# A change to a kernel

A Trainium2 kernel in raw Bass. Each change is traced through the code before it is run; then its result is given, and at the end why.

## The inputs

From the reference program:

~~~python
kernel_name = 'mk_seq_postln_d1_jaxref_r4_719219'
_drawn_inputs = setup_inputs
def setup_inputs(seed: int=0):
    np.random.seed(seed)
    _w = jnp.asarray
    def _L0_attn_setup():
        import jax, jax.numpy as jnp
        import numpy as np
        D_MODEL, D_STATE, DT_RANK = (256, 16, 64)
        B_SZ, T_LEN = (2, 512)
        key = jax.random.key(seed)
        k1, k2, k3, k4 = jax.random.split(key, 4)
        x = jax.random.normal(k1, (B_SZ, T_LEN, D_MODEL), dtype=jnp.float32)
        W_xproj = jax.random.normal(k2, (DT_RANK + 2 * D_STATE, D_MODEL), dtype=jnp.float32) / np.sqrt(D_MODEL)
        W_dt = 0.01 * jax.random.normal(k3, (D_MODEL, DT_RANK), dtype=jnp.float32)
        b_dt = jax.random.uniform(k4, (D_MODEL,), dtype=jnp.float32, minval=-np.log(D_STATE), maxval=np.log(D_STATE))
        A_log = jnp.log(jnp.arange(1, D_STATE + 1, dtype=jnp.float32))[None, :].repeat(D_MODEL, axis=0)
        Dp = jnp.ones((D_MODEL,), dtype=jnp.float32)
        return {'x': x, 'W_xproj': W_xproj, 'W_dt': W_dt, 'b_dt': b_dt, 'A_log': A_log, 'Dp': Dp}
    _L0_attn_in = _L0_attn_setup()
    def _L0_ffn_setup():
        import jax, jax.numpy as jnp
        import numpy as np
        DIM = 256
        HIDDEN = 768
        SCALE = 1.0 / 127.0
        def _dequant(w_int, dtype):
            return w_int.astype(dtype) * jnp.asarray(SCALE, dtype)
        key = jax.random.key(seed)
        k_x, k_g, k_u, k_d = jax.random.split(key, 4)
        x = jax.random.normal(k_x, (4, 512, DIM), dtype=jnp.float32)
        w_gate = jax.random.randint(k_g, (HIDDEN, DIM), -127, 128, dtype=jnp.int32)
        w_up = jax.random.randint(k_u, (HIDDEN, DIM), -127, 128, dtype=jnp.int32)
        w_down = jax.random.randint(k_d, (DIM, HIDDEN), -127, 128, dtype=jnp.int32)
        return {'x': x, 'w_gate': w_gate, 'w_up': w_up, 'w_down': w_down}
    _L0_ffn_in = _L0_ffn_setup()
    _d = {'L0_attn_x': _L0_attn_in['x'], 'L0_attn_W_xproj': _L0_attn_in['W_xproj'], 'L0_attn_W_dt': _L0_attn_in['W_dt'], 'L0_attn_b_dt': _L0_attn_in['b_dt'], 'L0_attn_A_log': _L0_attn_in['A_log'], 'L0_attn_Dp': _L0_attn_in['Dp'], 'L0_ffn_w_gate': _L0_ffn_in['w_gate'], 'L0_ffn_w_up': _L0_ffn_in['w_up'], 'L0_ffn_w_down': _L0_ffn_in['w_down']}
    _x0 = _d['L0_attn_x']
    _d['L0_attn_x'] = jax.random.normal(jax.random.fold_in(jax.random.key(seed), 1), (16, 1024, 256), dtype=_x0.dtype)
    del _x0
    return _d
def setup_inputs(seed=0):
    import zlib
    import numpy as np
    out = dict(_drawn_inputs(seed))
    spreads = {'L0_attn_Dp': (1.0, 0.2)}
    factors = {}
    for name, (base, spread) in spreads.items():
        noise = np.random.default_rng([zlib.crc32(name.encode()), seed]).standard_normal(out[name].shape)
        drawn = base * np.exp(spread * noise) if base else spread * noise
        out[name] = jnp.asarray(drawn.astype(out[name].dtype))
    for name, factor in factors.items():
        out[name] = (out[name] * factor).astype(out[name].dtype)
    return out
~~~

## The kernel

This version passes the check below. Parts that the changes do not touch are left out, as marked.

~~~python
from contextlib import ExitStack
import concourse.bass as bass
from concourse import mybir
P = 128
F32 = mybir.dt.float32
BF16 = mybir.dt.bfloat16
F16 = mybir.dt.float16
I32 = mybir.dt.int32
ALU = mybir.AluOpType
ACT = mybir.ActivationFunctionType
T = 512
EPS = 1e-5
QUANT = 127.0
X1_SCALE = 2.0 ** 11
POOL_STATES = (0, 1, 2, 3, 4, 5, 6, 7, 9, 10, 11, 13, 14)
UB_AHEAD = 3
C_LAG = 1
CARRY_LAG = 0
CARRY_ZONE = 2
POOL_LAG = 1
SUM_LAG = {True: 3, False: 2}
AT = {
    "weights": (7, 1), "x_transposed": (0, 3), "x_out": (0, 0), "project": (1, 4), "rank_out": (2, 2),
    "bc_out": (2, 0), "project_dt": (4, 0), "softplus_abs": (5, 1), "softplus_exp": (5, 2),
    "softplus_log": (5, 3), "dt_of": (7, 2), "u_of": (10, 0), "u_transposed0": (12, 0), "u_out0": (13, 3),
    "u_transposed1": (14, 3), "u_out1": (14, 1), "z_out": (2, 2), "stats1": (3, 2), "mean1": (4, 2),
    "norm_log": (5, 1), "norm_exp": (5, 2), "shifts": (6, 1), "norm1_0": (5, 3), "norm1_1": (6, 0),
    "norm1_2": (6, 1), "norm1_3": (6, 3), "x1_transposed": (8, 2), "x1_high": (8, 1), "x1_low": (8, 2),
    "gate0": (9, 3), "gate1": (9, 3), "gate2": (10, 1), "gate3": (10, 1), "gate4": (10, 2), "gate5": (10, 2),
    "silu0": (9, 0), "silu1": (9, 0), "silu2": (9, 2), "silu3": (9, 2), "silu4": (10, 0), "silu5": (10, 0),
    "exp_table": (10, 0), "up0": (10, 2), "up1": (10, 2), "up2": (11, 1), "up3": (11, 3), "up4": (12, 2),
    "up5": (13, 4), "hidden0": (11, 0), "hidden1": (11, 0), "hidden2": (12, 0), "hidden3": (13, 0),
    "hidden4": (14, 2), "hidden5": (15, 0), "skip0": (8, 0), "skip1": (7, 2), "down0": (0, 2), "down1": (1, 0),
    "down2": (1, 2), "down3": (1, 2), "down4": (3, 1), "down5": (3, 1), "down6": (3, 1), "down7": (3, 2),
    "residual0": (2, 1), "residual1": (4, 2), "stats2": (5, 0), "mean2": (5, 1), "norm2_0": (9, 1),
    "norm2_1": (13, 3), "norm2_2": (15, 1), "norm2_3": (15, 1), "bc_turned": (9, 2), "bc_cols": (9, 3),
}
K_STATES = (3, 6, 7, 10, 13, 14, 15)
K_AHEAD = 2
K_SLOTS = 2
LATE = 12
STORE_AT = 10
DA_LEAD = {3: 2, 6: 3, 7: 3, 10: 3, 13: 2, 14: 2}
UB_SLOTS = 3
H_SLOTS = 8
def mamba_ffn_block(nc, x, w_xproj, w_dt, b_dt, a_log, d_skip, w_gate, w_up, w_down, out):
    BATCH, SEQ, D = x.shape
    N = a_log.shape[1]
    R = w_dt.shape[1]
    HID = w_gate.shape[0]
    DH = D // P
    NH = HID // P
    TT = T // P
    CHUNKS = BATCH * SEQ // T
    BC = 2 * N
    assert DH == 2 and SEQ == 2 * T and CHUNKS >= 4 and N == 16 and NH == 6 and R == 64 and R + 2 * BC == P
    NP = len(POOL_STATES)
    ND = N - NP
    DVE_STATES = [s for s in range(N) if s not in POOL_STATES]
    NK = len(K_STATES)
    B_STATES = [s for s in range(N) if s not in K_STATES]
    NB = N - NK
    B_RUNS = [[s for s in B_STATES if sum(k < s for k in K_STATES) == r] for r in range(NK + 1)]
    B_RUNS = [run for run in B_RUNS if run]
    RUN_OF = {s: r for r, run in enumerate(B_RUNS) for s in run}
    NR = len(B_RUNS)
    assert N % H_SLOTS == 0 and B_STATES[:2] == [0, 1]
    assert all(sum(AT[f"skip{a}"]) > max(SUM_LAG.values()) for a in range(2))
    assert all(2 <= DA_LEAD[s] < s and s in K_STATES for s in DA_LEAD)
    da_at = [s - DA_LEAD.get(s, 1) for s in K_STATES]
    assert da_at == sorted(da_at)
    sum_at = {s: s + SUM_LAG[s in POOL_STATES] for s in range(N)}
    SUM_ORDER = sorted(range(N), key=lambda s: (sum_at[s], s))
# ... lines 74 to 77 left out
    with ExitStack() as ctx:
        def sb(name, shape, dt):
            return ctx.enter_context(nc.sbuf_tensor(name, shape, dt))
        def ps(name, shape):
            return ctx.enter_context(nc.psum_tensor(name, shape, F32))
        def sem(name):
            return ctx.enter_context(nc.semaphore(name))
# ... lines 85 to 97 left out
        x_in = sb("x_in", [P, TT, D], F32)
        x_t = sb("x_t", [P, 2, DH, T], F32)
        rank_t = sb("rank_t", [R + 1, T], F32)
        ROWS = slice(R, R + BC)
        bc_rows = sb("bc_rows", [P, T], F32)
        bc_t = sb("bc_t", [P, 2, TT, BC], F32)
        dt = sb("dt", [P, 2, DH, T], F32)
        u = sb("u", [P, 2, DH, T], F32)
        b_bc = sb("b_bc", [P, NB, T], F32)
# ... lines 107 to 127 left out
        bc_dram = nc.dram_tensor("bc_rows_dram", (2, BC, T), F32, kind="Internal").ap()
# ... lines 129 to 134 left out
        p_bc = p_o[:, :, :].rearrange("p a d -> p (a d)").rearrange("p (k n) -> p k n", n=P)
        p_m = ps("p_m", [P, 2, T])
        tail_hid = h[:, 0:NH // DH, :, :].rearrange("p s q t -> p (s q) t")
        tail_ps = [ps_[:, a, :] for ps_ in (p_m, p_da) for a in range(2)]
        p_m_flat = p_m[:, :, :].rearrange("p a t -> p (a t)")
        s_small_in = sem("s_small_in")
        s_proj_in = sem("s_proj_in")
# ... lines 142 to 152 left out
        s_skip1 = sem("s_skip1")
        s_skip_diag = sem("s_skip_diag")
        s_xt_ps = sem("s_xt_ps")
        s_xt = sem("s_xt")
        s_proj_ps = sem("s_proj_ps")
        s_bt_ps = sem("s_bt_ps")
        s_rank = sem("s_rank")
        s_bt = sem("s_bt")
        s_dt_ps = sem("s_dt_ps")
        s_sp_abs = sem("s_sp_abs")
        s_sp_exp = sem("s_sp_exp")
        s_sp_log = sem("s_sp_log")
        s_dt = sem("s_dt")
        s_u = sem("s_u")
        s_rows = sem("s_rows")
        s_rows_dram = sem("s_rows_dram")
        s_b = [sem(f"s_b{r}") for r in range(NR)]
        s_ut_ps = sem("s_ut_ps")
        s_ut = sem("s_ut")
        s_ubt = sem("s_ubt")
        s_ub_ps = sem("s_ub_ps")
        s_ub = sem("s_ub")
        s_ub_first = sem("s_ub_first")
        s_da = sem("s_da")
        s_da_k = [sem(f"s_da_k{q}") for q in range(DH)]
# ... lines 178 to 201 left out
        block = ctx.enter_context(nc.Block())
        def wait(eng, s, value):
            if value > 0:
                eng.wait_ge(s, value)
        waited = {}
        def first_wait(eng, s, value):
            first = value > waited.get((eng, s.name), 0)
            if first:
                waited[eng, s.name] = value
            return first
        def units(c, s):
            return N * c + (s + 1)
        def wait_hc(eng, c, s):
            if s in POOL_STATES:
                wait(eng, s_hc_pool, NP * c + (POOL_STATES.index(s) + 1))
            else:
                wait(eng, s_hc_dve, ND * c + (sum(q not in POOL_STATES for q in range(s)) + 1))
        C_WRAPPED = sum(s + C_LAG >= N for s in DVE_STATES)
        def c_after_norm(s):
            return (s + C_LAG) % N > AT["norm_exp"][0]
        def k_units(c, s):
            return NK * c + (K_STATES.index(s) + 1)
        def ub_slot(c, i):
            return (NB * c + i) % UB_SLOTS
        def k_slot(c, i):
            return (NK * c + i) % K_SLOTS
        def slot_freed(eng, states, c, i, slots):
            n = len(states) * c + i - slots
            if n >= 0:
                value = DH * units(n // len(states), states[n % len(states)])
                if first_wait(eng, s_scan, value):
                    eng.wait_ge(s_scan, value)
        def unit_at(c, s, k, par):
            if s + k < 0:
                return c - 1, s + k + N, 1 - par
            if s + k >= N:
                return c + 1, s + k - N, 1 - par
            return c, s + k, par
        def sums(c, s):
            return N * c + (SUM_ORDER.index(s) + 1)
        def over_chunks(eng, step, tail):
            step(0, 0, 0, True, True, False, False)
            step(1, 1, 0, True, True, True, False)
            for c in range(2, CHUNKS - 2):
                step(c, c % 2, c // 2, True, True, True, True)
            step(CHUNKS - 2, 0, CHUNKS // 2 - 1, True, True, True, True)
            step(CHUNKS - 1, 1, CHUNKS // 2 - 1, False, True, True, True)
            tail(CHUNKS - 1)
        def due_at(s, zone):
            return lambda job: AT[job] == (s, zone)
        SMALL_LOADS = 4
        WEIGHT_BATCHES = 2 * DH + 2
        @block.sync
        def _(sp):
# ... lines 256 to 269 left out
            for q in range(DH):
                sp.dma_start(w_rows[2 + q].bitcast(I32), w_down[q * P:(q + 1) * P, :]).then_inc(s_w_in, 16)
            wait(sp, s_xt_ps, 1)
            sp.dma_start(x_in[:, :, :], x_chunks[1]).then_inc(s_x_in, 16)
            def store(c):
                sp.wait_ge(s_out_ready, TT * (c + 2))
                sp.dma_start(out_chunks[c],
                             res_n[:, :, :]).then_inc(s_out, 16)
            def load(c):
                wait(sp, s_xt_ps, c)
                sp.dma_start(x_in[:, :, :],
                             x_chunks[c]).then_inc(s_x_in, 16)
            def rows_out(c, par):
                sp.wait_ge(s_rows, c + 1)
                sp.dma_start(bc_dram[par], bc_rows[ROWS, :]).then_inc(s_rows_dram, 16)
                sp.wait_ge(s_rows_dram, 16 * (c + 1))
            def broadcast_b(c, r, par):
                first, last = B_RUNS[r][0], B_RUNS[r][-1]
                i, n = B_STATES.index(first), last + 1 - first
                if c > 0:
                    wait(sp, s_ub, NB * (c - 1) + i + n)
                sp.dma_start(b_bc[:, i:i + n, :], bc_dram[par:par + 1, first:last + 1, :].broadcast_to(
                    [P, n, T])).then_inc(s_b[r], 16)
            def broadcast_c(c, s, par):
                i = POOL_STATES.index(s)
                if c > 0:
                    wait(sp, s_hc_pool, NP * (c - 1) + i + 1)
                sp.dma_start(c_bc[:, i:i + 1, :],
                             bc_dram[par:par + 1, N + s:N + s + 1, :].broadcast_to(
                                 [P, 1, T])).then_inc(s_c[i], 16)
            freed = [(run[-1] - UB_AHEAD + 1, 0, r) for r, run in enumerate(B_RUNS)]
            freed += [(s + POOL_LAG + 1, 1, s) for s in POOL_STATES]
            def broadcasts(c, par, first, last):
                for unit, kind, which in sorted(freed):
                    if first <= unit < last:
                        (broadcast_c if kind else broadcast_b)(c, which, par)
            rows_out(0, 0)
            broadcasts(0, 0, -N, LATE)
            def step(c, par, batch, nxt, core, prev, last):
                if core:
                    broadcasts(c, par, LATE, 2 * N)
                if nxt and c + 2 < CHUNKS:
                    load(c + 2)
                if nxt:
                    rows_out(c + 1, 1 - par)
                    broadcasts(c + 1, 1 - par, -N, STORE_AT)
                if last:
                    store(c - 2)
                if nxt:
                    broadcasts(c + 1, 1 - par, STORE_AT, LATE)
            def tail(c):
                store(c - 1)
                for a in range(2):
                    sp.wait_ge(s_out_ready, TT * (c + 1) + 2 * (a + 1))
                    sp.dma_start(out_chunks[c][:, 2 * a:2 * a + 2, :],
                                 res_n[:, 2 * a:2 * a + 2, :]).then_inc(s_out, 16)
            over_chunks(sp, step, tail)
            sp.wait_ge(s_out, 16 * (CHUNKS + 2))
        @block.gpsimd
        def _(pool):
            nc.gpsimd.memset(ident[:, :], 0.0).then_inc(s_fill, 1)
            pool.wait_ge(s_fill, 1)
            nc.gpsimd.affine_select(out=ident[:, :], in_=ident[:, :], compare_op=ALU.not_equal, fill=1.0,
                                    base=0, pattern=[[-1, P]], channel_multiplier=1).then_inc(s_const, 1)
            def u_of(c, par):
                if first_wait(pool, s_dt, c + 1):
                    pool.wait_ge(s_dt, c + 1)
                nc.gpsimd.tensor_tensor(u[:, par, :, :], dt[:, par, :, :], x_t[:, par, :, :],
                                        ALU.mult).then_inc(s_u, 1)
            def times_b(c, s, par):
                i = B_STATES.index(s)
                if first_wait(pool, s_u, c + 1):
                    pool.wait_ge(s_u, c + 1)
                if first_wait(pool, s_b[RUN_OF[s]], 16 * (c + 1)):
                    pool.wait_ge(s_b[RUN_OF[s]], 16 * (c + 1))
                slot_freed(pool, B_STATES, c, i, UB_SLOTS)
                nc.gpsimd.tensor_tensor(ub[:, ub_slot(c, i), :, :], u[:, par, :, :],
                                        b_bc[:, i:i + 1, :].broadcast_to([P, DH, T]),
                                        ALU.mult).then_inc(s_ub, 2 if c == 0 and i == 1 else 1)
            def times_c(c, s, par, batch):
                i = POOL_STATES.index(s)
                if par == 0:
                    pool.wait_ge(s_carry, units(batch, s))
                elif first_wait(pool, s_scan, 2 * units(c, s)):
                    pool.wait_ge(s_scan, 2 * units(c, s))
                pool.wait_ge(s_c[i], 16 * (c + 1))
                nc.gpsimd.tensor_tensor(h[:, s % H_SLOTS, :, :], h[:, s % H_SLOTS, :, :],
                                        c_bc[:, i:i + 1, :].broadcast_to([P, DH, T]),
                                        ALU.mult).then_inc(s_hc_pool, 1)
            for s in range(1, UB_AHEAD):
                if s in B_STATES:
                    times_b(0, s, 0)
            def step(c, par, batch, nxt, core, prev, last):
                for s in range(N):
                    ca, sa, pa = unit_at(c, s, UB_AHEAD, par)
                    for zone in range(2):
                        due = due_at(s, zone)
                        if nxt and due("u_of"):
                            u_of(c + 1, 1 - par)
                        if zone == 0:
                            if core and (sa >= UB_AHEAD or nxt) and sa in B_STATES:
                                times_b(ca, sa, pa)
                        elif core and s - POOL_LAG in POOL_STATES:
                            times_c(c, s - POOL_LAG, par, batch)
            def tail(c):
                pass
            over_chunks(pool, step, tail)
        @block.scalar
        def _(act):
            nc.scalar.preload_act_table_set("natural_log_exp_and_others")
            act.wait_ge(s_xt_ps, 1)
            nc.scalar.copy(x_t[:, 0, :, :], p_m[:, :, :]).then_inc(s_xt, 1)
            act.wait_ge(s_wt_ps, 1)
            w_proj_t = p_y[:, 0, 0:DH * (R + BC)].rearrange("p (q r) -> p q r", q=DH)
            nc.scalar.copy(wt_proj[:, :, :], w_proj_t).then_inc(s_wt, 1)
            nc.scalar.copy(wt_dt[0:R, :, :], p_y[0:R, 1, 0:DH * P].rearrange(
                "p (q r) -> p q r", q=DH)).then_inc(s_wt, 1)
            ffn_weights = ([wt_gate[:, q, :] for q in range(DH)] + [wt_up[:, q, :] for q in range(DH)]
                           + [wt_down[:, 3 * q:3 * q + 3, :].rearrange("p j d -> p (j d)") for q in range(2)])
            def weights_out(n):
                act.wait_ge(s_wt_ps, n + 2)
                nc.scalar.copy(ffn_weights[n], p_m_flat[:, 0:HID]).then_inc(s_wt, 1)
            def x_out(c, par):
                act.wait_ge(s_xt_ps, c + 1)
                nc.scalar.copy(x_t[:, par, :, :], p_m[:, :, :]).then_inc(s_xt, 1)
            def rank_out(c):
                act.wait_ge(s_proj_ps, c + 1)
                nc.scalar.copy(rank_t[0:R, :], p_m[0:R, 0, :]).then_inc(s_rank, 1)
            def bc_out(c):
                act.wait_ge(s_proj_ps, c + 1)
                if first_wait(act, s_rows_dram, 16 * c):
                    act.wait_ge(s_rows_dram, 16 * c)
                wait(act, s_ones, 4)
                if first_wait(act, s_bt_ps, c):
                    act.wait_ge(s_bt_ps, c)
                nc.scalar.copy(bc_rows[ROWS, :], p_m[ROWS, 0, :]).then_inc(s_rows, 1)
            def bc_cols(c, par):
                act.wait_ge(s_bt_ps, c + 1)
                if first_wait(act, s_c_ps, ND * (c - 1)):
                    act.wait_ge(s_c_ps, ND * (c - 1))
                if first_wait(act, s_ubt, TT * NK * (c - 1)):
                    act.wait_ge(s_ubt, TT * NK * (c - 1))
                nc.scalar.copy(bc_t[:, par, :, :], p_bc[:, :, ROWS]).then_inc(s_bt, 1)
            def softplus_abs(c, par):
                act.wait_ge(s_dt_ps, c + 1)
                nc.scalar.activation(dt[:, par, :, :], p_m[:, :, :], ACT.Abs).then_inc(s_sp_abs, 1)
            def softplus_exp(c, par):
                act.wait_ge(s_sp_abs, c + 1)
                nc.scalar.activation(dt[:, par, :, :], dt[:, par, :, :], ACT.Exp, scale=-1.0).then_inc(s_sp_exp, 1)
            def softplus_log(c, par):
                act.wait_ge(s_sp_exp, c + 1)
                nc.scalar.activation(dt[:, par, :, :], dt[:, par, :, :], ACT.Ln, bias=1.0).then_inc(s_sp_log, 1)
            def carry(c, s):
                if first_wait(act, s_scan, 2 * units(c, s)):
                    act.wait_ge(s_scan, 2 * units(c, s))
                nc.scalar.copy(h_carry[:, s, :], h[:, s % H_SLOTS, :, T - 1]).then_inc(s_carry, 1)
            def decay(c, s, par, q):
                if first_wait(act, s_dt, c + 1):
                    act.wait_ge(s_dt, c + 1)
                if s in K_STATES:
                    i = K_STATES.index(s)
                    slot_freed(act, K_STATES, c, i, K_SLOTS)
                    da, done = da_k[:, k_slot(c, i), q, :], s_da_k[q]
                else:
                    if first_wait(act, s_scan, 2 * units(c, s) - 2 + q - 1):
                        act.wait_ge(s_scan, 2 * units(c, s) - 2 + q - 1)
                    da, done = p_da[:, q, :], s_da
                nc.scalar.activation(da, dt[:, par, q, :], ACT.Exp, scale=neg_a[:, q, s:s + 1]).then_inc(done, 1)
            def u_out(c, a):
                act.wait_ge(s_ut_ps, 2 * c + a + 1)
                if first_wait(act, s_ubt, TT * NK * c):
                    act.wait_ge(s_ubt, TT * NK * c)
                nc.scalar.copy(u_t[:, 2 * a:2 * a + 2, :], p_o[:, :, :]).then_inc(s_ut, 1)
            def times_b(c, s, par, half):
                i = K_STATES.index(s)
                if half == 0:
                    if first_wait(act, s_bt, c + 1):
                        act.wait_ge(s_bt, c + 1)
                    if first_wait(act, s_ut, 2 * (c + 1)):
                        act.wait_ge(s_ut, 2 * (c + 1))
                    if first_wait(act, s_ub_ps, DH * (k_units(c, s) - K_SLOTS)):
                        act.wait_ge(s_ub_ps, DH * (k_units(c, s) - K_SLOTS))
                for k in range(2 * half, 2 * half + 2):
                    nc.scalar.activation(ub_t[:, k_slot(c, i), k, :], u_t[:, k, :], ACT.Identity,
                                         scale=bc_t[:, par, k, s:s + 1]).then_inc(s_ubt, 1)
            def z_out(c):
                act.wait_ge(s_y, N * (c + 1))
                nc.scalar.copy(z[:, :, :], p_y_tok).then_inc(s_z, 1)
            def norm1(c, k, x1=x1):
                if first_wait(act, s_ln, c + 1):
                    act.wait_ge(s_ln, c + 1)
                if x1 is not x_in:
                    if first_wait(act, s_res, 2 * (c - 1) + k // 2 + 1):
                        act.wait_ge(s_res, 2 * (c - 1) + k // 2 + 1)
                nc.scalar.activation(x1[:, k, :], z[:, k, :], ACT.Identity, bias=shift[:, 0, k:k + 1],
                                     scale=rstd[:, 0, k:k + 1]).then_inc(s_x1, 1)
            def x1_high(c):
                act.wait_ge(s_x1t_ps, c + 1)
                nc.scalar.mul(x1_t[:, 0, :, :], p_m[:, :, :], X1_SCALE).then_inc(s_x1_hi, 1)
            def silu(c, j, bank=None, hid=hid):
                act.wait_ge(s_gate_ps, NH * c + (j + 1))
                nc.scalar.activation(hid[:, j, :], p_m[:, j % 2, :] if bank is None else bank, ACT.Silu,
                                     scale=1.0 / (QUANT * X1_SCALE)).then_inc(s_silu, 1)
            def exp_table():
                nc.scalar.preload_act_table_set("natural_log_exp_and_others")
            def norm_log(call, c1, c2, k=slice(0, 2), tiles=slice(0, TT)):
                wait(act, s_mean[0], c1)
                wait(act, s_mean[1], c2)
                nc.scalar.activation(log_var[:, k, tiles], mean_var[:, k, tiles, 1], ACT.Ln,
                                     bias=eps[:, :]).then_inc(s_log_var, 1)
            def norm_exp(call, k=slice(0, 2), tiles=slice(0, TT)):
                act.wait_ge(s_log_var, call)
                if call < CHUNKS:
                    used = ND * call + sum(not c_after_norm(s) for s in DVE_STATES) - C_WRAPPED
                else:
                    used = ND * CHUNKS
                if first_wait(act, s_hc_dve, used):
                    act.wait_ge(s_hc_dve, used)
                nc.scalar.activation(rstd[:, k, tiles], log_var[:, k, tiles], ACT.Exp, scale=-0.5)
                nc.scalar.activation(p_rstd[:, k, tiles], log_var[:, k, tiles], ACT.Exp,
                                     scale=-0.5).then_inc(s_rstd, 1)
            def norm2(c, call, k, halves=2):
                if first_wait(act, s_ln, call):
                    act.wait_ge(s_ln, call)
                if first_wait(act, s_res, 2 * c + halves):
                    act.wait_ge(s_res, 2 * c + halves)
                if k == 0:
                    act.wait_ge(s_out, 16 * (c + 1))
                nc.scalar.activation(res_n[:, k, :], res[:, k, :], ACT.Identity, bias=shift[:, 1, k:k + 1],
                                     scale=rstd[:, 1, k:k + 1]).then_inc(s_out_ready, 1)
# ... lines 500 to 504 left out
            softplus_exp(0, 0)
            softplus_log(0, 0)
            act.wait_ge(s_neg_a, 1)
            act.wait_ge(s_skip1, 1)
# ... lines 509 to 516 left out
            def step(c, par, batch, nxt, core, prev, last):
                for s in range(N):
                    for zone in range(4):
                        due = due_at(s, zone)
                        if prev and due("z_out"):
                            z_out(c - 1)
# ... lines 523 to 527 left out
                            bc_out(c + 1)
                        if nxt and due("bc_cols"):
                            bc_cols(c + 1, 1 - par)
                        for a in range(2):
                            if nxt and due(f"u_out{a}"):
                                u_out(c + 1, a)
                        if nxt and due("softplus_abs"):
                            softplus_abs(c + 1, 1 - par)
                        if nxt and due("softplus_exp"):
                            softplus_exp(c + 1, 1 - par)
                        if nxt and due("softplus_log"):
                            softplus_log(c + 1, 1 - par)
                        if (prev or last) and due("norm_log"):
                            norm_log(c, c if prev else 0, c - 1 if last else 0)
                        if (prev or last) and due("norm_exp"):
                            norm_exp(c)
                        for k in range(TT):
                            if prev and due(f"norm1_{k}"):
                                norm1(c - 1, k)
                        if prev and due("x1_high"):
                            x1_high(c - 1)
                        for j in range(NH):
                            if prev and due(f"silu{j}"):
                                silu(c - 1, j)
                        if prev and due("exp_table"):
                            exp_table()
                        for k in range(TT):
                            if last and due(f"norm2_{k}"):
                                norm2(c - 2, c, k)
                        if nxt and not prev and zone == 0 and s - AT["weights"][0] - 1 in range(WEIGHT_BATCHES):
                            weights_out(s - AT["weights"][0] - 1)
                        if zone % 2 == 0:
                            ck, sk, pk = unit_at(c, s, K_AHEAD, par)
                            if core and (sk >= K_AHEAD or nxt) and sk in K_STATES:
                                times_b(ck, sk, pk, zone // 2)
                        else:
                            for ahead in sorted({1, *DA_LEAD.values()}):
                                ce, se, pe_ = unit_at(c, s, ahead, par)
                                if DA_LEAD.get(se, 1) == ahead and core and (se >= ahead or nxt):
                                    decay(ce, se, pe_, zone // 2)
                        if zone == CARRY_ZONE:
                            cq, sq, pq = unit_at(c, s, -CARRY_LAG, par)
                            if pq == 0 and (core if s >= CARRY_LAG else prev):
# ... lines 571 to 590 left out
            over_chunks(act, step, tail)
        @block.vector
        def _(dve):
            nc.vector.memset(rank_t[R:R + 1, :], 1.0).then_inc(s_ones, 1)
            nc.vector.memset(mean_var[:, 1, :, :], 1.0).then_inc(s_ones, 1)
            nc.vector.memset(eps[:, :], EPS).then_inc(s_ones, 1)
            nc.vector.memset(bc_rows[:, :], 0.0).then_inc(s_ones, 1)
            dve.wait_ge(s_a_exp, 1)
            nc.vector.tensor_scalar_mul(neg_a[:, :, :], neg_a[:, :, :], -1.0).then_inc(s_neg_a, 1)
            nc.vector.tensor_scalar_add(skip1[:, :], skip_raw[:, :], 1.0).then_inc(s_skip1, 1)
            def weights_to_float():
                dve.wait_ge(s_w_in, 16 * len(w_rows))
                for rows in w_rows:
                    nc.vector.tensor_copy(rows, rows.bitcast(I32)).then_inc(s_wfloat, 1)
            def dt_of(c, par):
                dve.wait_ge(s_sp_log, c + 1)
                nc.vector.scalar_tensor_tensor(dt[:, par, :, :], p_m[:, :, :], 0.0, dt[:, par, :, :],
                                               ALU.max, ALU.add).then_inc(s_dt, 1)
            def scan(c, s, par, batch, q):
                if s in K_STATES:
                    dve.wait_ge(s_ub_ps, DH * (k_units(c, s) - 1) + q + 1)
                    dve.wait_ge(s_da_k[q], k_units(c, s))
                    da, dbx = da_k[:, k_slot(c, K_STATES.index(s)), q, :], p_da[:, q, :]
                else:
                    i = B_STATES.index(s)
                    dve.wait_ge(s_da, DH * (NB * c + i) + q + 1)
                    if c == 0 and s == 0:
                        dve.wait_ge(s_ub_first, 1)
                    elif q == 0:
                        dve.wait_ge(s_ub, NB * c + (i + 1))
                    da, dbx = p_da[:, q, :], ub[:, ub_slot(c, i), q, :]
                if q == 0:
                    ch, sh, _ = unit_at(c, s, -H_SLOTS, par)
                    if ch >= 0:
                        if first_wait(dve, s_y, sums(ch, sh)):
                            dve.wait_ge(s_y, sums(ch, sh))
                if par == 0:
                    initial = 0.0
                else:
                    initial = h_carry[:, s, q:q + 1]
                    if q == 0:
                        dve.wait_ge(s_carry, units(batch, s))
                nc.vector.tensor_tensor_scan(h[:, s % H_SLOTS, q, :], da, dbx, initial, ALU.mult, ALU.add).then_inc(s_scan, 1)
            def times_c(c, s, par, batch):
                i = DVE_STATES.index(s)
                dve.wait_ge(s_c_ps, ND * c + (i + 1))
                if par == 0:
                    dve.wait_ge(s_carry, units(batch, s))
                elif first_wait(dve, s_scan, 2 * units(c, s)):
                    dve.wait_ge(s_scan, 2 * units(c, s))
                nc.vector.tensor_tensor(h[:, s % H_SLOTS, :, :], h[:, s % H_SLOTS, :, :],
                                        p_c[:, :, :].broadcast_to([P, DH, T]),
                                        ALU.mult).then_inc(s_hc_dve, 1)
            def norm_stats(k, src, tiles=range(TT)):
                for t in tiles:
                    nc.vector.bn_stats(stats[:, k, t, :], src[:, t, :]).then_inc(s_stats[k], 1)
            def norm_mean(k, tiles=range(TT)):
                for t in tiles:
                    ins = nc.vector.bn_aggr(mean_var[:, k, t, :], stats[:, k, t, :])
                ins.then_inc(s_mean[k], 1)
            def shifts(call, k=slice(0, 2), tiles=slice(0, TT)):
                dve.wait_ge(s_rstd, call)
                nc.vector.scalar_tensor_tensor(shift[:, k, tiles], mean_var[:, k, tiles, 0], -1.0,
                                               p_rstd[:, k, tiles], ALU.mult, ALU.mult).then_inc(s_ln, 1)
            def x1_low(c):
                dve.wait_ge(s_x1_hi, c + 1)
                nc.vector.scalar_tensor_tensor(x1_t[:, 1, :, :], p_m[:, :, :], X1_SCALE, x1_t[:, 0, :, :],
                                               ALU.mult, ALU.subtract).then_inc(s_x1_lo, 1)
            def hidden(c, j, bank=None, hid=hid):
                dve.wait_ge(s_up_ps, NH * c + (j + 1))
                nc.vector.scalar_tensor_tensor(hid[:, j, :], p_m[:, j % 2, :] if bank is None else bank,
                                               1.0 / (QUANT * X1_SCALE), hid[:, j, :],
                                               ALU.mult, ALU.mult).then_inc(s_hid, 1)
            def residual(c, a, x1=x1):
                dve.wait_ge(s_o_ps, TT * c + 2 * (a + 1))
                dve.wait_ge(s_out_ready, TT * c + 2 * (a + 1))
                nc.vector.scalar_tensor_tensor(
                    res[:, 2 * a:2 * a + 2, :], p_o[:, :, :], 1.0 / QUANT,
                    x1[:, 2 * a:2 * a + 2, :], ALU.mult, ALU.add).then_inc(s_res, 1)
            weights_to_float()
            dt_of(0, 0)
            dve.wait_ge(s_dt, 1)
            dve.wait_ge(s_xt, 1)
            nc.vector.tensor_tensor(u[:, 0, :, :], dt[:, 0, :, :], x_t[:, 0, :, :], ALU.mult).then_inc(s_u, 1)
            dve.wait_ge(s_u, 1)
            dve.wait_ge(s_b[0], 16)
            nc.vector.tensor_tensor(ub[:, 0, :, :], u[:, 0, :, :], b_bc[:, 0:1, :].broadcast_to([P, DH, T]),
                                    ALU.mult).then_inc(s_ub_first, 1)
            def step(c, par, batch, nxt, core, prev, last):
                for s in range(N):
                    cb, sb_, pb = unit_at(c, s, -1, par)
                    last_unit = core and s > 0 or prev and s == 0
                    for zone in range(3):
                        due = due_at(s, zone)
                        if last:
                            for a in range(2):
                                if due(f"residual{a}"):
                                    residual(c - 2, a)
                        if prev and due("stats1"):
                            dve.wait_ge(s_z, c)
                            norm_stats(0, z)
                        if last and due("stats2"):
                            if first_wait(dve, s_res, 2 * (c - 1)):
                                dve.wait_ge(s_res, 2 * (c - 1))
                            norm_stats(1, res)
                        if nxt and due("dt_of"):
                            dt_of(c + 1, 1 - par)
                        if (prev or last) and due("shifts"):
                            shifts(c)
                        if prev and due("x1_low"):
                            x1_low(c - 1)
                        if prev and due("mean1"):
                            norm_mean(0)
                        if last and due("mean2"):
                            norm_mean(1)
                        for j in range(NH):
                            if prev and due(f"hidden{j}"):
                                hidden(c - 1, j)
                        if prev and AT["mean1"] == (s, zone + 1):
                            dve.wait_ge(s_stats[0], TT * c)
                        if last and AT["mean2"] == (s, zone + 1):
                            dve.wait_ge(s_stats[1], TT * (c - 1))
                        if zone == 0:
                            if core:
                                scan(c, s, par, batch, 0)
                        elif zone == 1:
                            if core:
                                scan(c, s, par, batch, 1)
# ... lines 719 to 749 left out
        def _(pe):
            pe.wait_ge(s_const, 1)
            pe.wait_ge(s_x_in, 16)
            for q in range(DH):
                for k in range(TT):
                    ins = nc.tensor.transpose(p_m[:, q, k * P:(k + 1) * P], x_in[:, k, q * P:(q + 1) * P], ident[:, :])
            ins.then_inc(s_xt_ps, 1)
            pe.wait_ge(s_proj_in, 16 * 2)
            for q in range(DH):
                nc.tensor.transpose(p_y[:, 0, q * (R + BC):(q + 1) * (R + BC)],
                                    w_xproj_rows[:, q * P:(q + 1) * P], ident[0:R + BC, 0:R + BC])
            for q in range(DH):
                ins = nc.tensor.transpose(p_y[0:R, 1, q * P:(q + 1) * P], w_dt_rows[:, q, :], ident[:, :])
            ins.then_inc(s_wt_ps, 1)
            def weights_transposed(n):
                if n == 0:
                    pe.wait_ge(s_wfloat, len(w_rows))
                    if first_wait(pe, s_dt, 2):
                        pe.wait_ge(s_dt, 2)
                else:
                    pe.wait_ge(s_wt, 2 + n)
                for b in range(NH):
                    if n < 2 * DH:
                        rows = w_rows[n // DH].rearrange("p (j d) -> p j d", d=D)
                        block = rows[:, b, (n % DH) * P:(n % DH + 1) * P]
                    else:
                        j = 3 * (n - 2 * DH) + b // DH
                        block = w_rows[2 + b % DH][:, j * P:(j + 1) * P]
                    ins = nc.tensor.transpose(p_m_flat[:, b * P:(b + 1) * P], block, ident[:, :])
                ins.then_inc(s_wt_ps, 1)
            def x_transposed(c):
                pe.wait_ge(s_x_in, 16 * (c + 1))
                if c < 2:
                    wait(pe, s_dt, c)
                elif c == 2:
                    pe.wait_ge(s_wt, 2 + WEIGHT_BATCHES)
                else:
                    wait(pe, s_hid, NH * (c - 2))
                for q in range(DH):
                    for k in range(TT):
                        ins = nc.tensor.transpose(p_m[:, q, k * P:(k + 1) * P],
                                                  x_in[:, k, q * P:(q + 1) * P], ident[:, :])
                ins.then_inc(s_xt_ps, 1)
            def project(c, par):
                pe.wait_ge(s_xt, c + 1)
                for q in range(DH):
                    ins = nc.tensor.matmul(p_m[0:R + BC, 0, :], wt_proj[:, q, :], x_t[:, par, q, :],
                                           start=(q == 0), stop=(q == DH - 1))
                ins.then_inc(s_proj_ps, 1)
            def project_dt(c):
                pe.wait_ge(s_rank, c + 1)
                if first_wait(pe, s_rows, c + 1):
                    pe.wait_ge(s_rows, c + 1)
                for q in range(DH):
                    ins = nc.tensor.matmul(p_m[:, q, :], wt_dt[:, q, :], rank_t[:, :], start=True, stop=True)
                ins.then_inc(s_dt_ps, 1)
            def u_transposed(c, par, a):
                if a == 0:
                    if first_wait(pe, s_u, c + 1):
                        pe.wait_ge(s_u, c + 1)
                    if first_wait(pe, s_bt, c + 1):
                        pe.wait_ge(s_bt, c + 1)
# ... lines 812 to 819 left out
            def ub_transposed(c, s, q):
                i = K_STATES.index(s)
                if q == 0:
                    pe.wait_ge(s_ubt, TT * k_units(c, s))
                if first_wait(pe, s_scan, 2 * units(c, s) - 2 + q - 1):
                    pe.wait_ge(s_scan, 2 * units(c, s) - 2 + q - 1)
                for k in range(TT):
                    ins = nc.tensor.transpose(p_da[:, q, k * P:(k + 1) * P],
                                              ub_t[:, k_slot(c, i), k, q * P:(q + 1) * P], ident[:, :])
                ins.then_inc(s_ub_ps, 1)
            def broadcast_c(c, s, par, normed=0):
                i = DVE_STATES.index(s)
                if normed and first_wait(pe, s_ln, normed):
                    pe.wait_ge(s_ln, normed)
                if first_wait(pe, s_bt, c + 1):
                    pe.wait_ge(s_bt, c + 1)
                if first_wait(pe, s_hc_dve, ND * c + i):
                    pe.wait_ge(s_hc_dve, ND * c + i)
                for k in range(TT):
                    ins = nc.tensor.transpose(p_c[:, 0, k * P:(k + 1) * P],
                                              bc_t[:, par, k, N + s:N + s + 1].broadcast_to([P, P]), ident[:, :])
                ins.then_inc(s_c_ps, 1)
            def bc_turned(c):
                if first_wait(pe, s_rows, c + 1):
                    pe.wait_ge(s_rows, c + 1)
                if first_wait(pe, s_res, 2 * (c - 2)):
                    pe.wait_ge(s_res, 2 * (c - 2))
                for k in range(TT):
                    ins = nc.tensor.transpose(p_bc[:, k, :], bc_rows[:, k * P:(k + 1) * P], ident[:, :])
                ins.then_inc(s_bt_ps, 1)
# ... lines 850 to 861 left out
                ins.then_inc(s_y, 1)
            def skip(c, par, a):
                for k in range(2 * a, 2 * a + 2):
                    for q in range(DH):
                        nc.tensor.matmul(p_y_tok[:, k, q * P:(q + 1) * P],
                                         x_t[:, par, q, k * P:(k + 1) * P], skip_diag[:, q, :],
                                         start=False, stop=False, skip_group_check=True)
            def x1_transposed(c, nxt, last, x1=x1):
                pe.wait_ge(s_x1, TT * (c + 1))
                if nxt:
                    if first_wait(pe, s_dt, c + 3):
                        pe.wait_ge(s_dt, c + 3)
                elif last:
                    wait(pe, s_hid, NH * c)
                for q in range(DH):
                    for k in range(TT):
                        ins = nc.tensor.transpose(p_m[:, q, k * P:(k + 1) * P],
                                                  x1[:, k, q * P:(q + 1) * P], ident[:, :])
                ins.then_inc(s_x1t_ps, 1)
            def gate(c, j):
                if first_wait(pe, s_x1_lo, c + 1):
                    pe.wait_ge(s_x1_lo, c + 1)
                if j >= 2:
                    pe.wait_ge(s_silu, NH * c + (j - 1))
                for n in range(2 * DH):
                    ins = nc.tensor.matmul(p_m[:, j % 2, :], wt_gate[:, n % DH, j * P:(j + 1) * P],
                                           x1_t[:, n // DH, n % DH, :],
                                           start=(n == 0), stop=(n == 2 * DH - 1))
                ins.then_inc(s_gate_ps, 1)
            def up(c, j):
                if j >= 2:
                    pe.wait_ge(s_hid, NH * c + (j - 1))
                else:
                    pe.wait_ge(s_silu, NH * c + (NH - 1 + j))
                for n in range(2 * DH):
                    ins = nc.tensor.matmul(p_m[:, j % 2, :], wt_up[:, n % DH, j * P:(j + 1) * P],
                                           x1_t[:, n // DH, n % DH, :],
                                           start=(n == 0), stop=(n == 2 * DH - 1))
                ins.then_inc(s_up_ps, 1)
            def down(c, k, half, turned, hid=hid):
                if k == 0 and half == 0:
                    pe.wait_ge(s_hid, NH * (c + 1))
                    wait(pe, s_bt, turned)
                    wait(pe, s_ut, 2 * turned)
                if k % 2 == 0 and half == 0:
                    if first_wait(pe, s_res, 2 * c + k // 2):
# ... lines 908 to 922 left out
            def step(c, par, batch, nxt, core, prev, last):
                for s in range(N):
                    for zone in range(5):
                        due = due_at(s, zone)
                        if last:
                            for i in range(2 * TT):
# ... lines 929 to 944 left out
                        if prev and due("x1_transposed"):
                            x1_transposed(c - 1, nxt, last)
                        if nxt and not prev and zone == 2 and s - AT["weights"][0] in range(WEIGHT_BATCHES):
                            weights_transposed(s - AT["weights"][0])
                        for j in range(NH):
                            if prev and due(f"gate{j}"):
                                gate(c - 1, j)
                        for j in range(NH):
                            if prev and due(f"up{j}"):
                                up(c - 1, j)
                        if zone == 0 and core and s in K_STATES:
                            ub_transposed(c, s, 1)
                        if zone == 1:
                            cb, sb_, pb = unit_at(c, s, -C_LAG, par)
                            if (core if s >= C_LAG else prev) and sb_ in DVE_STATES:
                                broadcast_c(cb, sb_, pb, c if c_after_norm(sb_) else c - 1)
                        if zone == 3 and core and s + 1 in K_STATES:
                            ub_transposed(c, s + 1, 0)
                        if zone in (2, 4):
# ... lines 964 to 967 left out
            def tail_gate(c, j):
                if first_wait(pe, s_x1_lo, c + 1):
                    pe.wait_ge(s_x1_lo, c + 1)
                if j >= 4:
                    pe.wait_ge(s_silu, NH * c + (j - 3))
                for n in range(2 * DH):
                    ins = nc.tensor.matmul(tail_ps[j % 4], wt_gate[:, n % DH, j * P:(j + 1) * P],
                                           x1_t[:, n // DH, n % DH, :],
                                           start=(n == 0), stop=(n == 2 * DH - 1))
                ins.then_inc(s_gate_ps, 1)
            def tail_up(c, j):
                if j < 4:
                    pe.wait_ge(s_silu, NH * c + (j + 3))
                else:
                    pe.wait_ge(s_hid, NH * c + (j - 3))
                for n in range(2 * DH):
                    ins = nc.tensor.matmul(tail_ps[(NH + j) % 4], wt_up[:, n % DH, j * P:(j + 1) * P],
                                           x1_t[:, n // DH, n % DH, :],
                                           start=(n == 0), stop=(n == 2 * DH - 1))
                ins.then_inc(s_up_ps, 1)
# ... lines 988 to 1010 left out
_INS = ['L0_attn_x', 'L0_attn_W_xproj', 'L0_attn_W_dt', 'L0_attn_b_dt', 'L0_attn_A_log', 'L0_attn_Dp',
        'L0_ffn_w_gate', 'L0_ffn_w_up', 'L0_ffn_w_down']
def kernel(**inputs):
# ... lines 1014 to 1019 left out
    for name in _INS:
        a = _np.ascontiguousarray(inputs[name])
        arrays[f"in_{name}"] = a
        args.append(nc.dram_tensor(f"in_{name}", a.shape, _mybir.dt.from_np(a.dtype), kind="ExternalInput").ap())
    out = nc.dram_tensor("out_x", inputs['L0_attn_x'].shape, _mybir.dt.float32, kind="ExternalOutput").ap()
# ... lines 1025 to 1028 left out
~~~

## The check

Each version is built for the chip and then run in the instruction-level simulator with its race detector on. The run must end, and the outputs must be finite and agree with the reference within bounds. A version can fail by a data race, a semaphore race, a deadlock, NaN or inf, wrong values, a read of memory that it has not written, or a refusal by the build. The simulator fills memory that was never written with NaN and refuses most reads of bytes that still belong to an earlier tile.

## Change 1, to the kernel above

~~~diff
--- before.py
+++ after.py
@@ -22,7 +22,7 @@
 AT = {
     "weights": (7, 1), "x_transposed": (0, 3), "x_out": (0, 0), "project": (1, 4), "rank_out": (2, 2),
     "bc_out": (2, 0), "project_dt": (4, 0), "softplus_abs": (5, 1), "softplus_exp": (5, 2),
-    "softplus_log": (5, 3), "dt_of": (7, 2), "u_of": (10, 0), "u_transposed0": (12, 0), "u_out0": (13, 3),
+    "softplus_log": (5, 3), "dt_of": (7, 2), "u_mult": (8, 0), "dt_out": (7, 3), "u_transposed0": (12, 0), "u_out0": (13, 3),
     "u_transposed1": (14, 3), "u_out1": (14, 1), "z_out": (2, 2), "stats1": (3, 2), "mean1": (4, 2),
     "norm_log": (5, 1), "norm_exp": (5, 2), "shifts": (6, 1), "norm1_0": (5, 3), "norm1_1": (6, 0),
     "norm1_2": (6, 1), "norm1_3": (6, 3), "x1_transposed": (8, 2), "x1_high": (8, 1), "x1_low": (8, 2),
@@ -162,6 +162,7 @@
         s_sp_abs = sem("s_sp_abs")
         s_sp_exp = sem("s_sp_exp")
         s_sp_log = sem("s_sp_log")
+        s_dt_sum = sem("s_dt_sum")
         s_dt = sem("s_dt")
         s_u = sem("s_u")
         s_rows = sem("s_rows")
@@ -331,11 +332,6 @@
             pool.wait_ge(s_fill, 1)
             nc.gpsimd.affine_select(out=ident[:, :], in_=ident[:, :], compare_op=ALU.not_equal, fill=1.0,
                                     base=0, pattern=[[-1, P]], channel_multiplier=1).then_inc(s_const, 1)
-            def u_of(c, par):
-                if first_wait(pool, s_dt, c + 1):
-                    pool.wait_ge(s_dt, c + 1)
-                nc.gpsimd.tensor_tensor(u[:, par, :, :], dt[:, par, :, :], x_t[:, par, :, :],
-                                        ALU.mult).then_inc(s_u, 1)
             def times_b(c, s, par):
                 i = B_STATES.index(s)
                 if first_wait(pool, s_u, c + 1):
@@ -363,9 +359,6 @@
                 for s in range(N):
                     ca, sa, pa = unit_at(c, s, UB_AHEAD, par)
                     for zone in range(2):
-                        due = due_at(s, zone)
-                        if nxt and due("u_of"):
-                            u_of(c + 1, 1 - par)
                         if zone == 0:
                             if core and (sa >= UB_AHEAD or nxt) and sa in B_STATES:
                                 times_b(ca, sa, pa)
@@ -419,6 +412,9 @@
             def softplus_log(c, par):
                 act.wait_ge(s_sp_exp, c + 1)
                 nc.scalar.activation(dt[:, par, :, :], dt[:, par, :, :], ACT.Ln, bias=1.0).then_inc(s_sp_log, 1)
+            def dt_out(c, par):
+                act.wait_ge(s_u, c + 1)
+                nc.scalar.copy(dt[:, par, :, :], p_m[:, :, :]).then_inc(s_dt, 1)
             def carry(c, s):
                 if first_wait(act, s_scan, 2 * units(c, s)):
                     act.wait_ge(s_scan, 2 * units(c, s))
@@ -537,6 +533,8 @@
                             softplus_exp(c + 1, 1 - par)
                         if nxt and due("softplus_log"):
                             softplus_log(c + 1, 1 - par)
+                        if nxt and due("dt_out"):
+                            dt_out(c + 1, 1 - par)
                         if (prev or last) and due("norm_log"):
                             norm_log(c, c if prev else 0, c - 1 if last else 0)
                         if (prev or last) and due("norm_exp"):
@@ -604,8 +602,13 @@
                     nc.vector.tensor_copy(rows, rows.bitcast(I32)).then_inc(s_wfloat, 1)
             def dt_of(c, par):
                 dve.wait_ge(s_sp_log, c + 1)
-                nc.vector.scalar_tensor_tensor(dt[:, par, :, :], p_m[:, :, :], 0.0, dt[:, par, :, :],
-                                               ALU.max, ALU.add).then_inc(s_dt, 1)
+                nc.vector.scalar_tensor_tensor(p_m[:, :, :], p_m[:, :, :], 0.0, dt[:, par, :, :],
+                                               ALU.max, ALU.add).then_inc(s_dt_sum, 1)
+            def u_mult(c, par):
+                dve.wait_ge(s_dt_sum, c)
+                if first_wait(dve, s_xt, c + 1):
+                    dve.wait_ge(s_xt, c + 1)
+                nc.vector.tensor_tensor(u[:, par, :, :], p_m[:, :, :], x_t[:, par, :, :], ALU.mult).then_inc(s_u, 1)
             def scan(c, s, par, batch, q):
                 if s in K_STATES:
                     dve.wait_ge(s_ub_ps, DH * (k_units(c, s) - 1) + q + 1)
@@ -668,7 +671,9 @@
                     res[:, 2 * a:2 * a + 2, :], p_o[:, :, :], 1.0 / QUANT,
                     x1[:, 2 * a:2 * a + 2, :], ALU.mult, ALU.add).then_inc(s_res, 1)
             weights_to_float()
-            dt_of(0, 0)
+            dve.wait_ge(s_sp_log, 1)
+            nc.vector.scalar_tensor_tensor(dt[:, 0, :, :], p_m[:, :, :], 0.0, dt[:, 0, :, :],
+                                           ALU.max, ALU.add).then_inc(s_dt, 1)
             dve.wait_ge(s_dt, 1)
             dve.wait_ge(s_xt, 1)
             nc.vector.tensor_tensor(u[:, 0, :, :], dt[:, 0, :, :], x_t[:, 0, :, :], ALU.mult).then_inc(s_u, 1)
@@ -695,6 +700,8 @@
                             norm_stats(1, res)
                         if nxt and due("dt_of"):
                             dt_of(c + 1, 1 - par)
+                        if nxt and due("u_mult"):
+                            u_mult(c + 1, 1 - par)
                         if (prev or last) and due("shifts"):
                             shifts(c)
                         if prev and due("x1_low"):
@@ -764,6 +771,8 @@
             def weights_transposed(n):
                 if n == 0:
                     pe.wait_ge(s_wfloat, len(w_rows))
+                    if first_wait(pe, s_u, 2):
+                        pe.wait_ge(s_u, 2)
                     if first_wait(pe, s_dt, 2):
                         pe.wait_ge(s_dt, 2)
                 else:
@@ -780,6 +789,7 @@
             def x_transposed(c):
                 pe.wait_ge(s_x_in, 16 * (c + 1))
                 if c < 2:
+                    wait(pe, s_u, c)
                     wait(pe, s_dt, c)
                 elif c == 2:
                     pe.wait_ge(s_wt, 2 + WEIGHT_BATCHES)
@@ -871,6 +881,8 @@
                 if nxt:
                     if first_wait(pe, s_dt, c + 3):
                         pe.wait_ge(s_dt, c + 3)
+                    if first_wait(pe, s_u, c + 3):
+                        pe.wait_ge(s_u, c + 3)
                 elif last:
                     wait(pe, s_hid, NH * c)
                 for q in range(DH):
~~~

### Trace

1. Hunks in order.
 - `AT` gains `"u_mult": (8, 0)` and `"dt_out": (7, 3)` and loses `"u_of"`.
 - Semaphore `s_dt_sum` is added.
 - GpSimd loses `u_of` with its `s_dt` wait, its `s_u` increment, and its call.
 - ScalarE gains `dt_out`: waits `s_u`, copies `p_m` (two banks) to `dt[:, par]`, increments `s_dt`; called in zone 3 after the softplus jobs.
 - VectorE `dt_of` now writes `p_m` in place and increments `s_dt_sum`; new `u_mult` writes `u`.
 - The prologue inlines the old chunk 0 form.
 - VectorE's step calls `u_mult`.
 - TensorE: `weights_transposed`, `x_transposed` and `x1_transposed` gain `s_u` waits.

2. Operand legality. `dt_of` is [128, 2, 512] fp32, with `p_m` as in0, `dt` (SBUF) as in1, and output `p_m`. `u_mult` reads `p_m` and `x_t` (SBUF). The Trainium skill's PSUM page allows VectorE one tensor input from PSUM and requires a 4-byte dtype for writes; both hold. The output has exactly the input's pattern, so each element is overwritten where it was read. ScalarE may read PSUM. The `bass` operands all start at partition 0.

3. Semaphore values. Chunk 0: the inlined op brings `s_dt` to 1, the prologue product brings `s_u` to 1, and `s_dt_sum` stays 0. Step 0 calls `dt_of(1, 1)`: `s_dt_sum` becomes 1. `u_mult(1, 1)` has `dve.wait_ge(s_dt_sum, c)`, so 1, an exact match. `s_u` becomes 2. `dt_out(1, 1)` waits `s_u >= 2`, then `s_dt` becomes 2. A middle trip, step 5, chunk 6: `s_dt_sum` 6, `s_u` 7, `s_dt` 7. The last with `nxt` is step 30 (CHUNKS is 32), chunk 31: 31, 32, 32. The seeming off-by-one is the missing chunk 0 increment, so it is right.

4. Does anything order the two VectorE ops, given that same-engine order does not make read-after-write safe? `u_mult` waits on `s_dt_sum`, attached to the producer. It also waits `s_xt >= c + 1`, which is the increment of that chunk's copy into `x_t`. Closed for both inputs.

5. Can the bank be touched by two engines at once? `softplus_abs` on ScalarE reads `p_m`; `dt_of` waits `s_sp_log`, which follows abs and exp through `s_sp_abs` and `s_sp_exp`. `dt_out` waits `s_u`, after `u_mult` has completed. The next TensorE write is `weights_transposed(0)` in step 0, with `s_u >= 2` and `s_dt >= 2`; in step 1 onwards it is `x1_transposed(c - 1, ...)`, whose `s_dt, c + 3` means step + 2, exactly the value `dt_out` of that step gives. In step 5 that is 7. In step 1 onwards VectorE's next use of `p_m` is `x1_low`, behind `s_x1_hi`. In the first step `x_transposed(1)` waits `s_u >= 1` and `s_dt >= 1`, both prologue values. No pair is left open on `p_m`.

6. `dt` itself. `dt_of` reads `dt[:, par]` while `dt_out` later overwrites it: the chain `s_dt_sum`, `u_mult`, `s_u`, `dt_out` orders that. Decay reads for the new chunk: `decay(c + 1, 0, ...)` comes at s = 15 with `first_wait(act, s_dt, c + 1)`, evaluated for the new chunk, so the ScalarE read after its own write has a semaphore. The old chunk's decays use the other parity. `softplus_abs` overwrites the half last read by ScalarE decays and by the earlier `dt_of`, whose completion ScalarE knows from `s_u`.

7. `u` changed writer, from GpSimd to VectorE. Step c writes `u[:, 1 - par]` for chunk c+1; its old readers are chunk c-1's. GpSimd's last product of that chunk is state 12, the last of `B_STATES` = 0, 1, 2, 4, 5, 8, 9, 11, 12. VectorE's scan of (c-1, 12) executed `dve.wait_ge(s_ub, NB * c + (i + 1))` with that chunk, value 9 for chunk 0, before `u_mult(2)`. In chunk 0 the second product adds 2 to `s_ub`, covering the one with `s_ub_first`, and 9 is still reached only at the ninth. `u_transposed` is partly left out, but its result feeds `u_out`, then `times_b` on ScalarE, then `ub_transposed`, and VectorE waited `s_ub_ps` for chunk c-1's K states. Both kinds of reader are finished.

8. New data for readers of `u`: GpSimd `times_b(c + 1, 0)` falls at s = 13 with `first_wait(pool, s_u, c + 1)` for its chunk. TensorE needs the same value for `u_transposed`; its earlier waits of that value in `x1_transposed` make `first_wait` skip a repeat, validly, as they sit earlier on that queue.

9. `x_t` overwrite: `x_out` for chunk c+3 follows `dt_out` of chunk c+1 on ScalarE, which waited for `u_mult`'s `s_u`. Closed by that wait.

10. Deadlock: ScalarE stops at (7, 3) until VectorE reaches (8, 0). What does VectorE need before that? `scan(c, 7, 0)` and `scan(c, 7, 1)` take `da_k` from decays with `DA_LEAD[7] = 3`, issued at s = 4, and `s_ub_ps` from TensorE at (6, 3) and (7, 0). ScalarE `times_b` for state 7 ran at s = 5. `s_y` for h slot 7 needs sums up to (c-1, 15), due at unit 17, that is s = 1. `dt_of` needs `softplus_log` at (5, 3). `times_c` states are 8, 12 and 15, none due here (some lines of that zone are left out). In step 8, `due("u_mult")` stands before `scan(c, 8, 0)`, so decay of state 8 half 1, issued after `dt_out`, is not needed yet. No cycle.

11. TensorE stops at (7, 2) in step 0 inside `weights_transposed(0)`. `ub_transposed(0, 7, 1)` was in zone 0, already issued. `weights_out(0)` on ScalarE comes at s = 8, after `dt_out`. In later steps it stops at (8, 2), later than everything `u_mult` needs; `x1_high` on ScalarE at (8, 1) is after `dt_out`. Both stops release.

12. Do two incrementers of `s_dt` make a semaphore race? VectorE adds the first, ScalarE the rest. `dt_out(1)` needs `s_u >= 2`, which VectorE issues after its own `wait_ge(s_dt, 1)`. TensorE's wait for 1 in `x_transposed(1)` precedes the projection that `dt_out(1)` depends on. ScalarE's wait for 1 is on its own queue. All ordered. `s_u` now has only VectorE as incrementer.

13. Values: the same max-plus-add in fp32, an fp32 copy and the same product; nothing is rounded differently.

14. Weighing: no fault was found in the printed lines. The riskiest new access is the in-place PSUM write followed by reads from two engines and a TensorE overwrite; `act.wait_ge(s_u, c + 1)` and the `s_dt` wait in `x1_transposed` close it. The parity reuse of `u` is closed by the `s_ub` waits in `scan`. Residual doubt lies in the omitted zone 2 lines. The forecast is a pass.

Verdict before the run: it passes the check (chance of passing: 90 in 100).

### Result

The version passed the check.

## Why change 1 passed

A near version failed with a data race:

~~~text
PsumBankConflict: PSUM bank conflict (core 0): DVE READ(p_m) and the earlier Activation READ(p_m) both use PSUM bank 6, partitions 0-31, and nothing orders them: the earlier instruction is Activation instruction #59 and engine DVE is only synchronized with Activation instructions through #54.
Prior Instruction I-3326 : ACT TensorCopy wait:S[s_dt_sum]>=1 out=[dt.float32@dt_set+1024:[[2048, 128], [1, 1024]]] in=[dt.float32@p_m_set:[[1024, 128], [1, 1024]]]  update:S[s_dt]++1
[cut]
~~~

From that version to this one:

~~~diff
--- before.py
+++ after.py
@@ -414,5 +414,5 @@
                 nc.scalar.activation(dt[:, par, :, :], dt[:, par, :, :], ACT.Ln, bias=1.0).then_inc(s_sp_log, 1)
             def dt_out(c, par):
-                act.wait_ge(s_dt_sum, c)
+                act.wait_ge(s_u, c + 1)
                 nc.scalar.copy(dt[:, par, :, :], p_m[:, :, :]).then_inc(s_dt, 1)
             def carry(c, s):
~~~

The weakest place is `p_m` after `dt_of`. Two engines now read the same two banks: VectorE in `u_mult`, for `u`, and ScalarE in `dt_out`, for `dt`. Both depend on the sum in `p_m`, but that dependency alone does not order the two reads. In this version `act.wait_ge(s_u, c + 1)` holds the copy until `u_mult` has completed. For chunk 1 that is `s_u` at 2: one from the prologue, one from `u_mult(1, 1)`.

The near version waited `s_dt_sum >= c` instead, which only shows that `dt_of` has finished. Its message prints that copy, with `wait:S[s_dt_sum]>=1` and `dt` as output, and a DVE read of `p_m` in bank 6, partitions 0-31, with nothing ordering them. The DVE instruction is not named; likely it is `u_mult(1, 1)`.

The rule comes from the message and the Trainium skill's PSUM page alike: two engines may not use one bank and quadrant unordered, and two reads count. The page reports such reads raising `PSUM_COLLISION` and mostly returning wrong data. The near version on a chip: not run.

In the kernel before the change, after ScalarE's ordered read in `softplus_abs`, only VectorE's `dt_of` read the projection in `p_m`. `dt_of` wrote `dt` in SBUF and GpSimd's `u_of` read it there, so the sum had no PSUM reader at all.

The trace in hindsight. The forecast was right. Step 5 decided it: it asked whether two engines can touch the bank at once and closed the copy with "`dt_out` waits `s_u`, after `u_mult` has completed", the line that differs in the near version. Step 14 names that line again. The recounts hold: 32 chunks; 6, 7, 7 at step 5; 31, 32, 32 at step 30; nine `B_STATES`.

Step 7 leaned on `u_transposed`, partly left out, and step 10 on VectorE's omitted zone 2 lines; the pass settles both for the simulator only.

To carry over. When a change leaves a result in PSUM for two engines to read, check that one reader is held until the other reader has completed; waiting for the producer alone leaves the two reads unordered on one bank and quadrant.
